# A change to a kernel

A Trainium2 kernel in raw Bass. Each change is traced through the code before it is run; then its result is given, and at the end why.

## The inputs

From the reference program:

~~~python
kernel_name = 'mk_conv_seq_d2_conv_nchw512_r4_034d18'
~~~

The reference program's inputs, by name, type and shape:

~~~text
x: float32 [32, 128, 32, 32]
L0_conv_W_theta: float32 [64, 128]
L0_conv_b_theta: float32 [64]
L0_conv_W_phi: float32 [64, 128]
L0_conv_b_phi: float32 [64]
L0_conv_W_fuse: float32 [128, 128]
L0_conv_b_fuse: float32 [128]
L1_conv_gn_w: float32 [128]
L1_conv_gn_b: float32 [128]
L1_conv_q_w: float32 [128, 128]
L1_conv_q_b: float32 [128]
L1_conv_k_w: float32 [128, 128]
L1_conv_k_b: float32 [128]
L1_conv_v_w: float32 [128, 128]
L1_conv_v_b: float32 [128]
L1_conv_p_w: float32 [128, 128]
L1_conv_p_b: float32 [128]
~~~

## The kernel

This version passes the check below. Parts that the changes do not touch are left out, as marked.

~~~python
from contextlib import ExitStack
import concourse.bass as bass
from concourse import mybir
F32 = mybir.dt.float32
F32R = mybir.dt.float32r
F16 = mybir.dt.float16
ALU = mybir.AluOpType
ACT = mybir.ActivationFunctionType
AX = mybir.AxisListType
C = 128
D = 64
P = 128
HALF = 512
EPS = 1e-5
GROUPS = 32
SLOTS = 16
PHASE = 8
GROUP = 4
# ... lines 19 to 27 stand in the diff
STAGE = {name: n % STAGES for n, name in enumerate(UNITS[s] for s in range(SLOTS) if UNITS[s][0] in "vw")}
H_SLOT = 2
# ... lines 30 to 35 stand in the diff
                   ident_in, group_avg_in, y):
    NB, _, N = x.shape
    KB = N // P
    assert N == PHASE * P == 2 * HALF and NB >= 5
    def tile_at(g):
        i, s = divmod(g, SLOTS)
        return int(0 <= i < NB) if s < PHASE else int(1 <= i <= NB)
# ... lines 43 to 51 stand in the diff
        if name in ("tp0", "tp1", "v0", "v1"):
            return int(-1 <= i <= NB - 2)
        if name in ("v2", "v3"):
            return int(0 <= i < NB)
        return int(name is not None and 1 <= i <= NB)
    def tp_at(g):
        return int(UNITS.get(g % SLOTS) in ("tp0", "tp1") and unit_at(g))
    def direct_at(g):
        return int(UNITS[g % SLOTS][0] in "tqk" and unit_at(g))
    def values_at(g):
        return int(UNITS[g % SLOTS][0] in "vw" and unit_at(g))
    def gn1_at(g):
        return int(UNITS.get(g % SLOTS) == "gn1" and unit_at(g))
    def h_at(g):
        i, s = divmod(g, SLOTS)
        return int(s == H_SLOT and 1 <= i <= NB)
# ... lines 68 to 73 stand in the diff
        return int(group_at(g - OUT_LAG + 3) and (g - OUT_LAG) % SLOTS >= PHASE)
    def before(what, i, s):
        if isinstance(i, int):
            return sum(what(g) for g in range(-SLOTS, SLOTS * i + s))
        at2, at3 = before(what, 2, s), before(what, 3, s)
        per = at3 - at2
        off = at2 - 2 * per
        return i * per + off if off >= 0 else i * per - (-off)
    def here(what, i, s):
        return bool(what(SLOTS * (i if isinstance(i, int) else 2) + s))
    def or_none(value):
        return max(value, 0) if isinstance(value, int) else value
# ... lines 86 to 94 stand in the diff
            return ctx.enter_context(nc.sbuf_tensor(name, shape, dt))
        def ps(name, shape):
            return ctx.enter_context(nc.psum_tensor(name, shape, F32))
        def sem(name):
            return ctx.enter_context(nc.semaphore(name))
# ... lines 100 to 106 stand in the diff
        w_q = sb("w_q", [C, C])
        w_k = sb("w_k", [C, C])
        p_t = sb("p_t", [C, C])
        v_n = sb("v_n", [C, C])
        w_pv = sb("w_pv", [C, C])
        w_hl = {n: sb(f"w_{n}_hl", [C, 2, C], F32R) for n in ("tp", "f", "q", "k", "pv")}
        xs = sb("xs", [C, N])
        xr = sb("xr", [C, N])
        x1 = sb("x1", [C, N])
        x1_res = sb("x1_res", [C, N])
        y_sb = sb("y_sb", [C, N])
        x_hi, x_lo = sb("x_hi", [C, N], F32R), sb("x_lo", [C, N], F32R)
        h = sb("h", [C, N])
        h_hi, h_lo = sb("h_hi", [C, N], F32R), sb("h_lo", [C, N], F32R)
# ... lines 121 to 135 stand in the diff
        s_ps = ps("s_ps", [P, 2, N])
        t_ps = [ps(f"t_ps{n}", [P, HALF]) for n in range(2)]
        o_ps = ps("o_ps", [C, HALF])
        m_ps = ps("m_ps", [C, HALF])
        def first_units(i):
            return isinstance(i, int) and i == -1
# ... lines 142 to 144 left out
        s_wload = sem("other_weights_loaded")
        s_const = sem("constants_set")
        s_scaled = sem("weights_scaled")
        s_wpv = sem("w_pv_product")
        s_wpv_sb = sem("w_pv_copied")
        s_whi = sem("weights_hi")
# ... lines 151 to 159 stand in the diff
        s_prob = sem("prob_ready")
# ... lines 161 to 170 stand in the diff
        s_evac = sem("unit_taken_by_act")
        s_theta = sem("theta_hi_ready")
        s_direct = sem("unit_hi_lo_ready")
# ... lines 174 to 178 left out
        s_xsplit = sem("x_split")
        s_stats = sem("bn_stats_ready")
        s_mv = sem("mean_var_ready")
        s_dev, s_dev2 = sem("dev_ready"), sem("dev2_ready")
# ... lines 183 to 186 left out
        s_carrier = sem("pool_wait_carrier")
        s_h = sem("h_split")
        block = ctx.enter_context(nc.Block())
# ... lines 190 to 196 stand in the diff
            for dst, src in LOADS0:
                sp.dma_start(dst, src).then_inc(s_wload0, 16)
            for dst, src in LOADS:
                sp.dma_start(dst, src).then_inc(s_wload, 16)
            def batch(t, b):
                return t[b] if isinstance(b, int) else t[bass.ds(b, 1)].rearrange("a c n -> c (a n)")
            def transposes(i, s):
# ... lines 204 to 232 stand in the diff
                half = int(UNITS[s][-1])
                cols = slice(half * HALF, (half + 1) * HALF)
                sp.wait_ge(s_direct, before(direct_at, i, s) + 1)
                sp.dma_start(phi2[0:D, :, cols].bitcast(F32), phi2[D:C, :, cols].bitcast(F32)).then_inc(s_phi, 16)
# ... lines 237 to 242 left out
            iterations(sp, body, first=-1)
            for half in range(2):
                sp.wait_ge(s_store[half], 16 * NB)
# ... lines 246 to 251 stand in the diff
                return mm
            def transposes(i, s, half):
                if not here(turned_at, i, s - T_LAG):
# ... lines 255 to 261 stand in the diff
                    mm = pe.transpose(t_ps[half][:, b * P:(b + 1) * P],
                                      e[:, (s - T_LAG) % 4, kb * P:(kb + 1) * P], ident[:, :])
                mm.then_inc(s_tr, 1)
            def scores(i, s, half):
                if not here(tile_at, i, s):
                    return
                n = before(tile_at, i, s)
                if half == 0:
                    pe.wait_ge(s_exp, or_none(n - 1))
# ... lines 271 to 281 left out
                else:
                    mm = product(out, [(q_hi[:, qs], k_hi[:, ks]), (q_hi[:, qs], k_lo[:, ks]),
                                       (q_lo[:, qs], k_hi[:, ks])])
                if half == 1:
                    mm.then_inc(s_scores, 1)
            def values(i, s):
                quarter = (s - PV_LAG) % GROUP
                first = s - PV_LAG - quarter
                if not here(tile_at, i, first):
                    return
# ... lines 292 to 298 stand in the diff
                        pe.wait_ge(s_split, before(values_at, i, 14))
# ... lines 300 to 322 stand in the diff
                elif name == "gn2":
                    pe.wait_ge(s_dev2, before(gn1_at, i, s))
                    mm = pe.matmul(out[:, 0:1], group_avg[:, :], dev2[:, :], start=True, stop=True)
                else:
                    part = int(name[-1])
                    half = part // 2 if name[0] in "vw" else part
                    if name[0] in "tv":
                        pe.wait_ge(s_xsplit, 2 * before(x_at, i, s) - 1 + half)
                        hi, lo, w = x_hi, x_lo, w_hl["tp" if name[0] == "t" else "f"]
                    else:
                        pe.wait_ge(s_h, 2 * before(h_at, i, s) - 1 + half)
                        hi, lo, w = h_hi, h_lo, w_hl[{"k": "k", "q": "q", "w": "pv"}[name[0]]]
                    if name[0] in "vw":
                        for b in range(2):
# ... lines 337 to 339 left out
                            mm = pe.matmul(out[:, 2 * b * C:(2 * b + 1) * C], lo[:, px], w[:, 0, :],
                                           start=False, stop=True)
                    else:
                        px = slice(half * HALF, (half + 1) * HALF)
                        mm = product(out[:, :], [(w[:, 0, :], hi[:, px]), (w[:, 0, :], lo[:, px]),
                                                  (w[:, 1, :], hi[:, px])])
                mm.then_inc(s_unit, 1)
            def body(i):
                for s in range(SLOTS):
                    transposes(i, s, 0)
# ... lines 350 to 355 stand in the diff
            pe.wait_ge(s_wload, 16 * len(LOADS))
# ... lines 357 to 362 stand in the diff
        @block.scalar
        def _(act):
            act.wait_ge(s_wload0, 16 * len(LOADS0))
            nc.scalar.activation(w_tp[:, 0:D], w_tp[:, 0:D], ACT.Copy, scale=D ** -0.5).then_inc(s_scaled, 1)
            nc.scalar.activation(vec_ready[0:D, 0:1], vec[0:D, B_TP:B_TP + 1], ACT.Copy,
                                 scale=D ** -0.5).then_inc(s_scaled, 1)
            nc.scalar.activation(vec_ready[D:C, 0:1], vec[D:C, B_TP:B_TP + 1], ACT.Copy).then_inc(s_scaled, 1)
            act.wait_ge(s_scaled, 3)
            def take_hi(i, s, half):
# ... lines 372 to 391 stand in the diff
                name, src = UNITS[s], bank(i, s)
                act.wait_ge(s_unit, before(unit_at, i, s) + 1)
                if name == "gn1":
                    nc.scalar.activation(gmv[:, :], src[:, 0:2], ACT.Copy).then_inc(s_evac, 1)
                    return
                if name == "gn2":
                    nc.scalar.activation(gvar[:, :], src[:, 0:1], ACT.Identity,
                                         bias=gmv[:, 1:2]).then_inc(s_evac, 1)
                    return
                if name[0] == "t":
                    act.wait_ge(s_scores, before(tile_at, i, PHASE))
                    cols = slice(int(name[-1]) * HALF, (int(name[-1]) + 1) * HALF)
                    nc.scalar.activation(theta2[0:D, cols], src[0:D, :], ACT.Identity,
                                         bias=vec_ready[0:D, 0:1]).then_inc(s_theta, 1)
                    nc.scalar.activation(phi2[D:C, 0, cols], src[D:C, :], ACT.Identity,
# ... lines 407 to 419 stand in the diff
                    act.wait_ge(s_gn, before(h_at, i, s) + 1)
                    act.wait_ge(s_unit, before(unit_at, i, 0))
                    nc.scalar.activation(h_hi[:, :], x1[:, :], ACT.Identity, scale=gn_a[:, 0:1],
                                         bias=gn_b[:, 0:1]).then_inc(s_hhi, 1)
                if here(x_at, i, s):
                    act.wait_ge(s_xs, 16 * (before(x_at, i, s) + 1))
                    act.wait_ge(s_unit, before(unit_at, i, 4))
                    nc.scalar.activation(x_hi[:, :], xs[:, :], ACT.Copy).then_inc(s_xhi, 1)
            def exponentials(i, s):
                s = s - 1
                if not here(tile_at, i, s):
# ... lines 431 to 448 stand in the diff
            act.wait_ge(s_wload, 16 * len(LOADS))
            nc.scalar.activation(w_q[:, :], w_q[:, :], ACT.Copy, scale=C ** -0.5).then_inc(s_scaled, 1)
            nc.scalar.activation(vec_ready[:, 1:2], vec[:, B_Q:B_Q + 1], ACT.Copy,
                                 scale=C ** -0.5).then_inc(s_scaled, 1)
            act.wait_ge(s_wpv, 1)
            nc.scalar.activation(w_pv[:, :], o_ps[:, 0:C], ACT.Copy).then_inc(s_wpv_sb, 1)
# ... lines 455 to 460 stand in the diff
            def split_weights(n):
                name, w = SPLITS[n]
                nc.vector.tensor_copy(w_hl[name][:, 0, :], w[:, :]).then_inc(s_whi, 1)
                dve.wait_ge(s_whi, n + 1)
                nc.vector.tensor_tensor(w_hl[name][:, 1, :], w[:, :], w_hl[name][:, 0, :].bitcast(F32),
                                        ALU.subtract).then_inc(s_weights, 1)
            dve.wait_ge(s_scaled, 1)
# ... lines 468 to 473 stand in the diff
                    return
# ... lines 475 to 520 stand in the diff
                half = (s - OUT_LAG) // GROUP % 2
                n = before(out0_at, i, s)
                dve.wait_ge(s_out, before(group_at, i, s - OUT_LAG) + 1)
                nc.vector.bn_stats(stats[:, half, :], x1[:, half * HALF:(half + 1) * HALF]).then_inc(s_stats, 1)
# ... lines 525 to 529 left out
            def unit_lo(i, s):
# ... lines 531 to 533 left out
                name, src = UNITS[s % SLOTS], bank(i, s)
                cols = slice(int(name[-1]) * HALF, (int(name[-1]) + 1) * HALF)
                if name[0] == "t":
                    dve.wait_ge(s_theta, before(tp_at, i, s) + 1)
                    nc.vector.scalar_tensor_tensor(out=theta2[D:C, cols], in0=src[0:D, :],
# ... lines 539 to 555 stand in the diff
                    take_lo(i, s, 0)
# ... lines 557 to 598 stand in the diff
                    pool.wait_ge(s_evac, before(unit_at, i, s) + 1)
                    nc.gpsimd.tensor_tensor(dev[:, :], mean_var[:, 0:1], gmv[:, 0:1], ALU.subtract).then_inc(s_dev, 1)
                    pool.wait_ge(s_dev, n + 1)
                    nc.gpsimd.tensor_tensor(dev2[:, :], dev[:, :], dev[:, :], ALU.mult).then_inc(s_dev2, 1)
                if UNITS.get(s) == "gn2" and here(unit_at, i, s):
                    n = before(h_at, i, 0)
                    pool.wait_ge(s_evac, before(unit_at, i, s) + 1)
                    scaled(gvar_eps[:, :], gvar[:, :], EPS, 1.0, ALU.add, ALU.mult).then_inc(s_veps, 1)
# ... lines 607 to 609 left out
                    nc.gpsimd.tensor_tensor(gn_a[:, :], rstd[:, :], vec[:, GN_W:GN_W + 1], ALU.mult).then_inc(s_gna, 1)
# ... lines 611 to 613 left out
                    nc.gpsimd.tensor_tensor(gn_b[:, :], vec[:, GN_B:GN_B + 1], gn_t[:, :],
                                            ALU.subtract).then_inc(s_gn, 1)
            def inputs_lo(i, s):
                if here(h_at, i, s):
                    n = before(h_at, i, s)
                    pool.wait_ge(s_gn, n + 1)
                    scaled(h[:, :], x1[:, :], gn_a[:, 0:1], gn_b[:, 0:1], ALU.mult,
                                            ALU.add).then_inc(s_h32, 1)
                if s in H_LO_SLOTS and here(h_at, i, H_SLOT):
                    half = H_LO_SLOTS.index(s)
# ... lines 624 to 635 stand in the diff
                name = UNITS[(s - 1) % SLOTS]
                n = before(values_at, i, s - 1)
                total, part = (stage[:, STAGE[name], :, t, :] for t in range(2))
                pool.wait_ge(s_evac, before(unit_at, i, s - 1) + 1)
                nc.gpsimd.tensor_tensor(total, total, part, ALU.add).then_inc(s_sum, 1)
                pool.wait_ge(s_pv, before(group_at, i, 0) if name[0] == "w"
                             else before(group_at, i, PHASE if s > PHASE else -PHASE))
                values = (v_hi[1], v_lo[1]) if name[0] == "w" else (v_hi[0], v_lo[0])
                hi, lo = (v[:, 2 * int(name[-1]):2 * int(name[-1]) + 2, :] for v in values)
# ... lines 645 to 647 left out
                rest(lo, total, hi, s_split)
            def body(i):
                for s in range(SLOTS):
                    normalise(i, s)
# ... lines 652 to 658 stand in the diff
           L1_conv_v_b, L1_conv_p_w, L1_conv_p_b):
    import numpy as np
# ... lines 661 to 684 left out
~~~

## The check

Each version is built for the chip and then run in the instruction-level simulator with its race detector on. The run must end, and the outputs must be finite and agree with the reference within bounds. A version can fail by a data race, a semaphore race, a deadlock, NaN or inf, wrong values, a read of memory that it has not written, or a refusal by the build. The simulator fills memory that was never written with NaN and refuses most reads of bytes that still belong to an earlier tile.

## Change 1, to the kernel above

~~~diff
--- before.py
+++ after.py
@@ -19,9 +19,11 @@
 T_LAG = 3
 PV_LAG = 7
 OUT_LAG = 11
-CROSSED = 0
-CAST_LAG = 5
 E_SCALE = 32768.0
+V_TOP = 16384.0
+BOUND_MIN = 1e-20
+NORM_MAX = 64.0
+CROSSED = (0,)
 UNITS = {0: "gn1", 1: "gn2", 2: "v2", 3: "v3", 4: "k0", 5: "k1", 6: "q0", 7: "w0", 8: "q1",
          9: "tp0", 10: "w1", 11: "tp1", 12: "w2", 13: "w3", 14: "v0", 15: "v1"}
 STAGES = 4
@@ -30,6 +32,11 @@
 H_LO_SLOTS = (3, 4)
 X_SLOT = 7
 X_LO_SLOTS = (8, 10)
+XS_SLOT = 11
+XR_SLOT = 6
+RES_SLOTS = (5, 9)
+BOUND_SLOT = 1
+SCALE_SLOT = 12
 INS = ["x", "w_theta_t", "w_phi_t", "w_fuse_t", "q_w_t", "k_w_t", "p_w_t", "v_w", "vectors", "ident", "group_avg"]
 B_TP, B_FUSE, B_Q, B_K, B_V, B_P, GN_W, GN_B = range(8)
 def attention_pair(nc: bass.Bass, x, w_theta_t, w_phi_t, w_fuse_t, q_w_t, k_w_t, p_w_t, v_w, vectors,
@@ -43,9 +50,9 @@
     def group_at(g):
         return int(g % GROUP == GROUP - 1 and tile_at(g))
     def crossed_at(g):
-        return int(tile_at(g) and g % GROUP == CROSSED)
+        return int(tile_at(g) and g % GROUP in CROSSED)
     def turned_at(g):
-        return int(tile_at(g) and g % GROUP != CROSSED)
+        return int(tile_at(g) and g % GROUP not in CROSSED)
     def unit_at(g):
         i, s = divmod(g, SLOTS)
         name = UNITS.get(s)
@@ -68,6 +75,17 @@
     def x_at(g):
         i, s = divmod(g, SLOTS)
         return int(s == X_SLOT and -1 <= i <= NB - 2)
+    def xs_at(g):
+        i, s = divmod(g, SLOTS)
+        return int(s == XS_SLOT and -1 <= i <= NB - 3)
+    def bound_at(g):
+        i, s = divmod(g, SLOTS)
+        return int(s == BOUND_SLOT and -1 <= i <= NB - 2)
+    def xr_at(g):
+        i, s = divmod(g, SLOTS)
+        return int(s == XR_SLOT and 0 <= i < NB)
+    def layer1_at(g):
+        return int(g % SLOTS >= PHASE and tile_at(g))
     def out0_at(g):
         return int(group_at(g - OUT_LAG + 3) and (g - OUT_LAG) % SLOTS < PHASE)
     def out1_at(g):
@@ -86,9 +104,9 @@
     def iterations(eng, body, first):
         for i in range(first, 2):
             body(i)
-        with eng.Fori(2, NB - 1) as i:
+        with eng.Fori(2, NB - 2) as i:
             body(i)
-        for i in (NB - 1, NB, NB + 1):
+        for i in (NB - 2, NB - 1, NB, NB + 1):
             body(i)
     with ExitStack() as ctx:
         def sb(name, shape, dt=F32):
@@ -100,7 +118,7 @@
         ident = sb("ident_sb", [P, P])
         group_avg = sb("group_avg_sb", [P, P])
         vec = sb("vec", [C, 8])
-        vec_ready = sb("vec_ready", [C, 3])
+        vec_ready = sb("vec_ready", [C, 5])
         neg_half = sb("neg_half", [C, 1])
         w_tp = sb("w_tp", [C, C])
         w_f = sb("w_f", [C, C])
@@ -121,15 +139,23 @@
         stage = sb("stage", [P, STAGES, 2, 2, C])
         theta2 = sb("theta2", [C, N], F32R)
         phi2 = sb("phi2", [C, 2, N], F32R)
-        q_hi, q_lo = sb("q_hi", [C, N], F32R), sb("q_lo", [C, N], F32R)
-        k_hi, k_lo = sb("k_hi", [C, N], F32R), sb("k_lo", [C, N], F32R)
-        v_hi = [sb(f"v_hi{n}", [P, KB, C], F32R) for n in range(2)]
-        v_lo = [sb(f"v_lo{n}", [P, KB, C], F32R) for n in range(2)]
+        q_hi, q_lo = sb("q_hi", [C, N], F16), sb("q_lo", [C, N], F16)
+        k_hi, k_lo = sb("k_hi", [C, N], F16), sb("k_lo", [C, N], F16)
+        v_hi = [sb(f"v_hi{n}", [P, KB, C], F16) for n in range(2)]
+        v_lo = [sb(f"v_lo{n}", [P, KB, C], F16) for n in range(2)]
         e = sb("e", [P, 4, N])
-        et = [sb(f"et{n}", [P, 2, KB, HALF], F32R) for n in range(2)]
-        pair = sb("pair", [P, 2, N], F16)
-        pair_t = sb("pair_t", [P, 2 * KB, P], F16)
+        et = [sb(f"et{n}", [P, GROUP, 2 * KB, P], F16) for n in range(2)]
+        pair = sb("pair", [P, len(CROSSED), 2, N], F16)
+        rden_e = sb("rden_e", [P, 4])
+        neg_raw = sb("neg_raw", [P, 4])
         neg_max, den, rden = sb("neg_max", [P, 4]), sb("den", [P, 4]), sb("rden", [P, 4])
+        ones = sb("ones", [C, P])
+        w_max, h_abs, h_max = sb("w_max", [C, 4]), sb("h_abs", [C, 2]), sb("h_max", [C, 1])
+        bound_in, bound1 = sb("bound_in", [C, 5]), sb("bound1", [P, 5])
+        sum1, clamped1, scale1 = sb("sum1", [P, 3]), sb("clamped1", [P, 3]), sb("scale1", [P, 3])
+        exp_scale, out_scale = sb("exp_scale", [P, 1]), [sb(f"out_scale{n}", [P, 1]) for n in range(2)]
+        x_max, x_bound = sb("x_max", [C, 1]), sb("x_bound", [C, 1])
+        clamped0, scale0 = sb("clamped0", [P, 1]), sb("scale0", [P, 1])
         stats, mean_var, gmv = sb("stats", [C, 2, 6]), sb("mean_var", [C, 2]), sb("gmv", [C, 2])
         dev, dev2, gvar, gvar_eps, rstd = (sb(n, [C, 1]) for n in ("dev", "dev2", "gvar", "gvar_eps", "rstd"))
         gn_a, gn_t, gn_b = (sb(n, [C, 1]) for n in ("gn_a", "gn_t", "gn_b"))
@@ -151,9 +177,11 @@
         s_weights = sem("weights_split")
         s_xs = sem("xs_loaded")
         s_xr = sem("xr_loaded")
-        s_copy = [sem(f"x1_res_copied{n}") for n in range(2)]
+        s_xr_bias = sem("xr_with_bias")
+        s_copy = [sem(f"x1_res_ready{n}") for n in range(2)]
         s_store = [sem(f"y_stored{n}") for n in range(2)]
         s_scores = sem("scores_ready")
+        s_raw = sem("neg_raw_ready")
         s_max = sem("neg_max_ready")
         s_exp = sem("exp_ready")
         s_rden = sem("rden_ready")
@@ -161,10 +189,18 @@
         s_tr = sem("transposed")
         s_thi = sem("et_hi_ready")
         s_tlo = sem("et_lo_ready")
+        s_rden_e = sem("rden_e_ready")
         s_pair_hi = sem("pair_hi_ready")
         s_pair = sem("pair_ready")
-        s_pair_t = sem("pair_transposed")
-        s_cast = sem("pair_cast")
+        s_pair_t = [sem(f"pair_transposed{n}") for n in range(len(CROSSED))]
+        s_w_max, s_h_abs, s_h_max = sem("w_max_ready"), sem("h_abs_ready"), sem("h_max_ready")
+        s_b_abs, s_bound_in = sem("biases_abs_ready"), sem("layer1_bound_terms")
+        s_bound1_ps, s_bound1 = sem("layer1_bound_product"), sem("layer1_bound_copied")
+        s_sum1, s_clamped1, s_scale1 = sem("layer1_bound_sum"), sem("layer1_bound_clamped"), sem("layer1_scales")
+        s_const1, s_w_scaled = sem("layer1_constants"), sem("layer1_weights_scaled")
+        s_xmax, s_xbound = sem("x_max_ready"), sem("x_bound_term")
+        s_bound0_ps, s_clamped0, s_scale0 = sem("layer0_bound_product"), sem("layer0_bound"), sem("layer0_scale")
+        s_oscale0 = sem("layer0_out_scale")
         s_pv = sem("value_product_ready")
         s_out = sem("output_taken")
         s_unit = sem("unit_ready")
@@ -190,7 +226,7 @@
         LOADS0 = ((w_tp[:, 0:D], w_theta_t), (w_tp[:, D:C], w_phi_t), (vec[:, :], vectors), (w_f[:, :], w_fuse_t))
         LOADS = ((ident[:, :], ident_in), (p_t[:, :], p_w_t), (v_n[:, :], v_w), (w_q[:, :], q_w_t),
                  (w_k[:, :], k_w_t), (group_avg[:, :], group_avg_in))
-        SPLITS = (("tp", w_tp), ("f", w_f), ("q", w_q), ("k", w_k), ("pv", w_pv))
+        SPLITS = (("tp", w_tp), ("f", w_f), ("pv", w_pv), ("q", w_q), ("k", w_k))
         @block.sync
         def _(sp):
             sp.dma_start(xs[:, :], x[0]).then_inc(s_xs, 16)
@@ -204,29 +240,27 @@
                 t = s - T_LAG
                 if not here(crossed_at, i, t):
                     return
-                n = before(crossed_at, i, t)
-                sp.wait_ge(s_pair, n + 1)
+                r = CROSSED.index(t % GROUP)
+                sp.wait_ge(s_pair, before(crossed_at, i, t) + 1)
                 sp.sem_inc(s_carrier)
-                sp.wait_ge(s_cast, n)
+                sp.wait_ge(s_pv, or_none(before(group_at, i, t - t % GROUP) - 1))
                 sp.sem_inc(s_carrier)
-                sp.dma_start_transpose(pair_t[:, :, :], pair[:, :, :].rearrange("q a n -> q (a n)")).then_inc(s_pair_t, 16)
+                sp.dma_start_transpose(et[t // GROUP % 2][:, t % GROUP, :, :],
+                                       pair[:, r, :, :].rearrange("q a n -> q (a n)")).then_inc(s_pair_t[r], 16)
             def image_loads(i, s):
                 if s == 0 and here(out0_at, i, OUT_LAG):
                     sp.wait_ge(s_out, before(group_at, i, -PHASE))
                     sp.dma_start(xr[:, :], batch(x, i)).then_inc(s_xr, 16)
-                if s == 1 and here(x_at, i, X_SLOT) and not first_units(i):
-                    sp.wait_ge(s_xsplit, 2 * before(x_at, i, 0))
-                    sp.dma_start(xs[:, :], batch(x, i + 1)).then_inc(s_xs, 16)
+                if here(xs_at, i, s):
+                    sp.wait_ge(s_xsplit, 2 * before(x_at, i, s))
+                    sp.dma_start(xs[:, :], batch(x, i + 2)).then_inc(s_xs, 16)
             def outputs(i, s):
-                if s not in (OUT_LAG - PHASE, OUT_LAG - PHASE + GROUP):
+                if s not in (OUT_LAG - PHASE, OUT_LAG - PHASE + GROUP) or not here(out1_at, i, s):
                     return
                 half = s // GROUP
                 cols = slice(half * HALF, (half + 1) * HALF)
                 sp.wait_ge(s_out, before(group_at, i, s + 1 - OUT_LAG + 3))
-                if here(out1_at, i, s):
-                    sp.dma_start(batch(y, i - 2)[:, cols], y_sb[:, cols]).then_inc(s_store[half], 16)
-                if here(h_at, i, H_SLOT):
-                    sp.dma_start(x1_res[:, cols], x1[:, cols]).then_inc(s_copy[half], 16)
+                sp.dma_start(batch(y, i - 2)[:, cols], y_sb[:, cols]).then_inc(s_store[half], 16)
             def phi_copies(i, s):
                 if UNITS[s][0] != "t" or not here(tp_at, i, s):
                     return
@@ -246,6 +280,7 @@
         @block.tensor
         def _(pe):
             pe.wait_ge(s_weights, 2)
+            pe.wait_ge(s_const, 2)
             def product(out, terms, start=True, stop=True):
                 for n, (lhs_t, rhs) in enumerate(terms):
                     mm = pe.matmul(out, lhs_t, rhs, start=start and n == 0, stop=stop and n == len(terms) - 1)
@@ -255,7 +290,7 @@
                     return
                 n = before(turned_at, i, s - T_LAG)
                 if half == 0:
-                    pe.wait_ge(s_prob, before(tile_at, i, s - T_LAG) + 1)
+                    pe.wait_ge(s_prob, n + 1)
                 pe.wait_ge(s_tlo, or_none(2 * n - 1 + half))
                 for b in range(GROUP):
                     kb = GROUP * half + b
@@ -292,7 +327,8 @@
                 layer = int(first % SLOTS >= PHASE)
                 if quarter == 0:
                     pe.wait_ge(s_tlo, 2 * before(turned_at, i, first + GROUP))
-                    pe.wait_ge(s_cast, before(crossed_at, i, first + GROUP))
+                    for r in range(len(CROSSED)):
+                        pe.wait_ge(s_pair_t[r], 16 * before(group_at, i, first) + 16)
                     if s == PV_LAG:
                         pe.wait_ge(s_split, before(values_at, i, 4))
                     if s == PV_LAG + PHASE:
@@ -300,23 +336,34 @@
                     pe.wait_ge(s_out, before(group_at, i, first))
                 g = first // GROUP % 2
                 for kb in (2 * quarter, 2 * quarter + 1):
-                    mm = product(o_ps[:, :], [(v_hi[layer][:, kb, :], et[g][:, 0, kb, :]),
-                                              (v_lo[layer][:, kb, :], et[g][:, 0, kb, :]),
-                                              (v_hi[layer][:, kb, :], et[g][:, 1, kb, :])],
+                    mm = product(o_ps[:, :], [(v_hi[layer][:, kb, :], et[g][:, :, kb, :]),
+                                              (v_lo[layer][:, kb, :], et[g][:, :, kb, :]),
+                                              (v_hi[layer][:, kb, :], et[g][:, :, KB + kb, :])],
                                  start=kb == 0, stop=kb == KB - 1)
                 if quarter == 3:
                     mm.then_inc(s_pv, 1)
+            def bound(i, s):
+                if not here(bound_at, i, s):
+                    return
+                pe.wait_ge(s_evac, before(unit_at, i, s))
+                pe.wait_ge(s_direct, before(direct_at, i, s))
+                pe.wait_ge(s_xbound, before(bound_at, i, s) + 1)
+                if here(unit_at, i, s):
+                    pe.wait_ge(s_dev2, before(gn1_at, i, s))
+                pe.matmul(m_ps[:, 1:2], ones[:, :], x_bound[:, :], start=True, stop=True).then_inc(s_bound0_ps, 1)
             def unit(i, s):
                 if not here(unit_at, i, s):
                     return
                 name = UNITS[s]
                 out = bank(i, s)
                 if first_units(i):
+                    pe.wait_ge(s_clamped0, before(bound_at, i, s))
                     pe.wait_ge(s_evac, or_none(before(unit_at, i, s) - 1))
                     pe.wait_ge(s_direct, or_none(before(unit_at, i, s) - 1))
                 else:
                     pe.wait_ge(s_evac, before(unit_at, i, s))
                     pe.wait_ge(s_direct, before(direct_at, i, s))
+                    pe.wait_ge(s_clamped0, before(bound_at, i, s))
                 if name == "gn1":
                     pe.wait_ge(s_mv, before(gn1_at, i, s) + 1)
                     mm = pe.matmul(out[:, 0:2], group_avg[:, :], mean_var[:, :], start=True, stop=True)
@@ -350,6 +397,7 @@
                     transposes(i, s, 1)
                     scores(i, s, 0)
                     scores(i, s, 1)
+                    bound(i, s)
                     unit(i, s)
                     values(i, s)
             body(-1)
@@ -357,6 +405,11 @@
             pe.wait_ge(s_evac, before(unit_at, 0, 0))
             pe.matmul(o_ps[:, 0:C], v_n[:, :], p_t[:, :], start=True, stop=True)
             pe.matmul(o_ps[:, C:C + 1], p_t[:, :], vec[:, B_V:B_V + 1], start=True, stop=True).then_inc(s_wpv, 1)
+            pe.wait_ge(s_scaled, 6)
+            pe.wait_ge(s_bound_in, 3)
+            pe.wait_ge(s_b_abs, 2)
+            pe.matmul(o_ps[:, 2 * C:2 * C + 5], ones[:, :], bound_in[:, :], start=True, stop=True).then_inc(s_bound1_ps, 1)
+            pe.wait_ge(s_bound1, 1)
             body(0)
             pe.wait_ge(s_weights, len(SPLITS))
             iterations(pe, body, first=1)
@@ -372,20 +425,21 @@
                 t = s - T_LAG
                 if not here(turned_at, i, t):
                     return
-                if half == 0 and t % GROUP == CROSSED + 1:
-                    act.wait_ge(s_pv, or_none(before(group_at, i, t) - 1))
+                if half == 0:
+                    act.wait_ge(s_pv, or_none(before(group_at, i, t - t % GROUP) - 1))
                 act.wait_ge(s_tr, 2 * before(turned_at, i, t) + 1 + half)
-                cols = slice(t % GROUP * P, (t % GROUP + 1) * P)
-                nc.scalar.activation(et[t // GROUP % 2][:, 0, GROUP * half:GROUP * (half + 1), cols],
+                nc.scalar.activation(et[t // GROUP % 2][:, t % GROUP, GROUP * half:GROUP * (half + 1), :],
                                      t_ps[half][:, :].rearrange("k (b q) -> k b q", b=GROUP),
                                      ACT.Copy).then_inc(s_thi, 1)
             def pair_hi(i, s):
-                t = s - T_LAG
+                t = s - 2
                 if not here(crossed_at, i, t):
                     return
-                act.wait_ge(s_prob, before(tile_at, i, t) + 1)
-                act.wait_ge(s_pair_t, 16 * before(crossed_at, i, t))
-                nc.scalar.activation(pair[:, 0, :], e[:, t % 4, :], ACT.Copy).then_inc(s_pair_hi, 1)
+                r = CROSSED.index(t % GROUP)
+                act.wait_ge(s_rden_e, before(crossed_at, i, t) + 1)
+                act.wait_ge(s_pair_t[r], 16 * before(group_at, i, t - t % GROUP))
+                nc.scalar.activation(pair[:, r, 0, :], e[:, t % 4, :], ACT.Identity,
+                                     scale=rden_e[:, t % 4:t % 4 + 1]).then_inc(s_pair_hi, 1)
             def take_unit(i, s):
                 if not here(unit_at, i, s):
                     return
@@ -407,13 +461,15 @@
                                          bias=vec_ready[D:C, 0:1]).then_inc(s_evac, 1)
                 elif name[0] in "vw":
                     act.wait_ge(s_split, or_none(before(values_at, i, s) + 1 - STAGES))
+                    if name[0] == "v":
+                        act.wait_ge(s_scale0, before(bound_at, i, 0 if s < SCALE_SLOT else s))
                     nc.scalar.activation(stage[:, STAGE[name], :, :, :],
-                                         src[:, :].rearrange("p (b t c) -> p b t c", b=2, t=2),
-                                         ACT.Copy).then_inc(s_evac, 1)
+                                         src[:, :].rearrange("p (b t c) -> p b t c", b=2, t=2), ACT.Identity,
+                                         scale=scale0[:, 0:1] if name[0] == "v" else scale1[:, 2:3]).then_inc(s_evac, 1)
                 else:
                     act.wait_ge(s_scores, before(tile_at, i, 0))
                     cols = slice(int(name[-1]) * HALF, (int(name[-1]) + 1) * HALF)
-                    hi, bias = (q_hi, vec_ready[:, 1:2]) if name[0] == "q" else (k_hi, vec[:, B_K:B_K + 1])
+                    hi, bias = (q_hi, vec_ready[:, 3:4]) if name[0] == "q" else (k_hi, vec_ready[:, 4:5])
                     nc.scalar.activation(hi[:, cols], src[:, :], ACT.Identity, bias=bias).then_inc(s_evac, 1)
             def inputs_hi(i, s):
                 if here(h_at, i, s):
@@ -431,18 +487,20 @@
                     return
                 n = before(tile_at, i, s)
                 act.wait_ge(s_max, n + 1)
-                if s % GROUP == CROSSED:
-                    act.wait_ge(s_pair, before(crossed_at, i, s))
+                if s % GROUP in CROSSED:
+                    act.wait_ge(s_pair, before(crossed_at, i, s - GROUP + 1))
                 else:
                     act.wait_ge(s_tr, 2 * before(turned_at, i, s - GROUP + 1))
-                nc.scalar.activation(e[:, s % 4, :], s_ps[:, s % 2, :], ACT.Exp, bias=neg_max[:, s % 4:s % 4 + 1],
+                scale = exp_scale[:, 0:1] if s % SLOTS >= PHASE else 1.0
+                nc.scalar.activation(e[:, s % 4, :], s_ps[:, s % 2, :], ACT.Exp, scale=scale,
+                                     bias=neg_max[:, s % 4:s % 4 + 1],
                                      accum_out=den[:, s % 4:s % 4 + 1]).then_inc(s_exp, 1)
             def body(i):
                 for s in range(SLOTS):
                     take_hi(i, s, 0)
                     take_hi(i, s, 1)
+                    exponentials(i, s)
                     pair_hi(i, s)
-                    exponentials(i, s)
                     take_unit(i, s)
                     inputs_hi(i, s)
             body(-1)
@@ -455,6 +513,8 @@
             nc.scalar.activation(vec_ready[:, 2:3], o_ps[:, C:C + 1], ACT.Identity,
                                  bias=vec[:, B_P:B_P + 1]).then_inc(s_scaled, 1)
             act.wait_ge(s_scaled, 6)
+            act.wait_ge(s_const1, 2)
+            act.wait_ge(s_w_scaled, 4)
             iterations(act, body, first=0)
         @block.vector
         def _(dve):
@@ -468,6 +528,17 @@
             split_weights(0)
             dve.wait_ge(s_wload0, 16 * len(LOADS0))
             split_weights(1)
+            def largest(to, of):
+                nc.vector.tensor_reduce(to, of, AX.X, ALU.max, apply_absolute_value=True).then_inc(s_w_max, 1)
+            def absolute(to, of, sem):
+                nc.vector.scalar_tensor_tensor(out=to, in0=of, scalar=-1.0, in1=of, op0=ALU.mult,
+                                               op1=ALU.max).then_inc(sem, 1)
+            largest(w_max[:, 3:4], w_f[:, :])
+            absolute(h_abs[:, :], vec[:, GN_W:GN_B + 1], s_h_abs)
+            dve.wait_ge(s_h_abs, 1)
+            nc.vector.scalar_tensor_tensor(out=h_max[:, :], in0=h_abs[:, 0:1], scalar=NORM_MAX, in1=h_abs[:, 1:2],
+                                           op0=ALU.mult, op1=ALU.add).then_inc(s_h_max, 1)
+            dve.wait_ge(s_h_max, 1)
             dve.wait_ge(s_scaled, 3)
             def reciprocal(i, s):
                 if not here(tile_at, i, s - 2):
@@ -475,46 +546,60 @@
                 dve.wait_ge(s_exp, before(tile_at, i, s - 2) + 1)
                 c = (s - 2) % 4
                 nc.vector.reciprocal(rden[:, c:c + 1], den[:, c:c + 1]).then_inc(s_rden, 1)
+                if here(crossed_at, i, s - 2):
+                    dve.wait_ge(s_rden, before(tile_at, i, s - 2) + 1)
+                    nc.vector.tensor_scalar(rden_e[:, c:c + 1], rden[:, c:c + 1], E_SCALE, None,
+                                            ALU.mult).then_inc(s_rden_e, 1)
             def take_lo(i, s, half):
                 t = s - T_LAG
                 if half == 0 and here(crossed_at, i, t):
+                    r = CROSSED.index(t % GROUP)
                     dve.wait_ge(s_pair_hi, before(crossed_at, i, t) + 1)
-                    nc.vector.tensor_tensor(pair[:, 1, :], e[:, t % 4, :], pair[:, 0, :],
-                                            ALU.subtract).then_inc(s_pair, 1)
+                    nc.vector.scalar_tensor_tensor(out=pair[:, r, 1, :], in0=e[:, t % 4, :],
+                                                   scalar=rden_e[:, t % 4:t % 4 + 1], in1=pair[:, r, 0, :],
+                                                   op0=ALU.mult, op1=ALU.subtract).then_inc(s_pair, 1)
                 if not here(turned_at, i, t):
                     return
                 dve.wait_ge(s_thi, 2 * before(turned_at, i, t) + 1 + half)
-                blocks, cols = slice(GROUP * half, GROUP * (half + 1)), slice(t % GROUP * P, (t % GROUP + 1) * P)
-                g = t // GROUP % 2
-                nc.vector.tensor_tensor(et[g][:, 1, blocks, cols],
+                tile = et[t // GROUP % 2][:, t % GROUP, :, :]
+                nc.vector.tensor_tensor(tile[:, KB + GROUP * half:KB + GROUP * (half + 1), :],
                                         t_ps[half][:, :].rearrange("k (b q) -> k b q", b=GROUP),
-                                        et[g][:, 0, blocks, cols].bitcast(F32), ALU.subtract).then_inc(s_tlo, 1)
+                                        tile[:, GROUP * half:GROUP * (half + 1), :], ALU.subtract).then_inc(s_tlo, 1)
             def maxima(i, s):
                 s = s - 1
                 if not here(tile_at, i, s):
                     return
                 dve.wait_ge(s_scores, before(tile_at, i, s) + 1)
-                nc.vector.tensor_reduce(neg_max[:, s % 4:s % 4 + 1], s_ps[:, s % 2, :], AX.X, ALU.max,
-                                        negate=True).then_inc(s_max, 1)
+                c = s % 4
+                if not here(layer1_at, i, s):
+                    nc.vector.tensor_reduce(neg_max[:, c:c + 1], s_ps[:, s % 2, :], AX.X, ALU.max,
+                                            negate=True).then_inc(s_max, 1)
+                    return
+                nc.vector.tensor_reduce(neg_raw[:, c:c + 1], s_ps[:, s % 2, :], AX.X, ALU.max,
+                                        negate=True).then_inc(s_raw, 1)
+                dve.wait_ge(s_raw, before(layer1_at, i, s) + 1)
+                nc.vector.tensor_scalar(neg_max[:, c:c + 1], neg_raw[:, c:c + 1], exp_scale[:, 0:1], None,
+                                        ALU.mult).then_inc(s_max, 1)
             def outputs(i, s):
                 first = s - OUT_LAG
                 half = first // GROUP % 2
                 cols = slice(half * HALF, (half + 1) * HALF)
                 if here(out0_at, i, s):
                     dve.wait_ge(s_pv, before(group_at, i, first) + 1)
-                    dve.wait_ge(s_xr, i * 16 + 16)
+                    dve.wait_ge(s_xr_bias, before(xr_at, i, s))
+                    dve.wait_ge(s_oscale0, before(xr_at, i, s))
                     dve.wait_ge(s_h, 2 * before(h_at, i, s))
                     dve.wait_ge(s_hhi, before(h_at, i, s))
-                    dve.wait_ge(s_copy[half], 16 * before(h_at, i, s))
-                    nc.vector.scalar_tensor_tensor(out=x1[:, cols], in0=o_ps[:, :], scalar=vec[:, B_FUSE:B_FUSE + 1],
-                                                   in1=xr[:, cols], op0=ALU.add, op1=ALU.add).then_inc(s_out, 1)
+                    dve.wait_ge(s_copy[half], before(h_at, i, s))
+                    nc.vector.scalar_tensor_tensor(out=x1[:, cols], in0=o_ps[:, :], scalar=out_scale[0][:, 0:1],
+                                                   in1=xr[:, cols], op0=ALU.mult, op1=ALU.add).then_inc(s_out, 1)
                 if here(out1_at, i, s):
                     dve.wait_ge(s_pv, before(group_at, i, first) + 1)
                     n = before(lambda g: out1_at(g) and (g - OUT_LAG) // GROUP % 2 == half, i, s)
-                    dve.wait_ge(s_copy[half], 16 * (n + 1))
+                    dve.wait_ge(s_copy[half], n + 1)
                     dve.wait_ge(s_store[half], 16 * n)
-                    nc.vector.scalar_tensor_tensor(out=y_sb[:, cols], in0=o_ps[:, :], scalar=vec_ready[:, 2:3],
-                                                   in1=x1_res[:, cols], op0=ALU.add, op1=ALU.add).then_inc(s_out, 1)
+                    nc.vector.scalar_tensor_tensor(out=y_sb[:, cols], in0=o_ps[:, :], scalar=out_scale[1][:, 0:1],
+                                                   in1=x1_res[:, cols], op0=ALU.mult, op1=ALU.add).then_inc(s_out, 1)
             def statistics(i, s):
                 if not here(out0_at, i, s):
                     return
@@ -539,17 +624,45 @@
                                                    scalar=vec_ready[0:D, 0:1], in1=theta2[0:D, cols].bitcast(F32),
                                                    op0=ALU.add, op1=ALU.subtract)
                     hi, lo, bias, rows = phi2[D:C, 0, cols], phi2[D:C, 1, cols], vec_ready[D:C, 0:1], slice(D, C)
+                    hi_read = hi.bitcast(F32)
                 elif name[0] == "q":
-                    hi, lo, bias, rows = q_hi[:, cols], q_lo[:, cols], vec_ready[:, 1:2], slice(0, C)
+                    hi, lo, bias, rows = q_hi[:, cols], q_lo[:, cols], vec_ready[:, 3:4], slice(0, C)
+                    hi_read = hi
                 else:
-                    hi, lo, bias, rows = k_hi[:, cols], k_lo[:, cols], vec[:, B_K:B_K + 1], slice(0, C)
+                    hi, lo, bias, rows = k_hi[:, cols], k_lo[:, cols], vec_ready[:, 4:5], slice(0, C)
+                    hi_read = hi
                 dve.wait_ge(s_evac, before(unit_at, i, s) + 1)
-                nc.vector.scalar_tensor_tensor(out=lo, in0=src[rows, :], scalar=bias, in1=hi.bitcast(F32),
+                nc.vector.scalar_tensor_tensor(out=lo, in0=src[rows, :], scalar=bias, in1=hi_read,
                                                op0=ALU.add, op1=ALU.subtract).then_inc(s_direct, 1)
+            def values_scale(i, s):
+                n = before(bound_at, i, 0)
+                if s == 0 and here(xr_at, i, XR_SLOT):
+                    dve.wait_ge(s_clamped0, n)
+                    nc.vector.tensor_scalar(out_scale[0][:, :], clamped0[:, :], 1 / E_SCALE, None,
+                                            ALU.mult).then_inc(s_oscale0, 1)
+                if s == 0 and here(bound_at, i, BOUND_SLOT):
+                    dve.wait_ge(s_xs, 16 * (n + 1))
+                    nc.vector.tensor_reduce(x_max[:, :], xs[:, :], AX.X, ALU.max,
+                                            apply_absolute_value=True).then_inc(s_xmax, 1)
+                    dve.wait_ge(s_xmax, n + 1)
+                    dve.wait_ge(s_bound0_ps, n)
+                    nc.vector.tensor_tensor(x_bound[:, :], x_max[:, :], w_max[:, 3:4], ALU.mult).then_inc(s_xbound, 1)
+                if s == BOUND_SLOT + 1 and here(bound_at, i, BOUND_SLOT):
+                    dve.wait_ge(s_bound0_ps, n + 1)
+                    if here(unit_at, i, BOUND_SLOT):
+                        dve.wait_ge(s_evac, before(unit_at, i, BOUND_SLOT) + 1)
+                    dve.wait_ge(s_oscale0, before(xr_at, i, s if isinstance(i, int) and i < 0 else SLOTS))
+                    nc.vector.tensor_scalar(clamped0[:, :], m_ps[:, 1:2], BOUND_MIN, 1 / V_TOP, ALU.max,
+                                            ALU.mult).then_inc(s_clamped0, 1)
+                if s == SCALE_SLOT and here(bound_at, i, BOUND_SLOT):
+                    dve.wait_ge(s_clamped0, n + 1)
+                    dve.wait_ge(s_evac, before(unit_at, i, 4))
+                    nc.vector.reciprocal(scale0[:, :], clamped0[:, :]).then_inc(s_scale0, 1)
             def body(i):
                 for s in range(SLOTS):
                     reciprocal(i, s)
                     maxima(i, s)
+                    values_scale(i, s)
                     unit_lo(i, s)
                     outputs(i, s)
                     statistics(i, s)
@@ -557,42 +670,73 @@
                     aggregate(i, s)
                     take_lo(i, s, 1)
             body(-1)
-            dve.wait_ge(s_scaled, 4)
+            dve.wait_ge(s_scaled, 5)
+            dve.wait_ge(s_wload, 16 * len(LOADS))
+            largest(w_max[:, 0:1], w_q[:, :])
+            largest(w_max[:, 1:2], w_k[:, :])
+            absolute(bound_in[:, 3:4], vec_ready[:, 1:2], s_b_abs)
+            absolute(bound_in[:, 4:5], vec[:, B_K:B_K + 1], s_b_abs)
+            dve.wait_ge(s_wpv_sb, 1)
             split_weights(2)
-            dve.wait_ge(s_wload, 16 * len(LOADS))
+            largest(w_max[:, 2:3], w_pv[:, :])
+            dve.wait_ge(s_w_max, 4)
+            for n in range(3):
+                nc.vector.tensor_tensor(bound_in[:, n:n + 1], w_max[:, n:n + 1], h_max[:, :],
+                                        ALU.mult).then_inc(s_bound_in, 1)
+            dve.wait_ge(s_bound1_ps, 1)
+            nc.vector.tensor_copy(bound1[:, :], o_ps[:, 2 * C:2 * C + 5]).then_inc(s_bound1, 1)
+            dve.wait_ge(s_bound1, 1)
+            nc.vector.tensor_tensor(sum1[:, 0:2], bound1[:, 0:2], bound1[:, 3:5], ALU.add).then_inc(s_sum1, 1)
+            nc.vector.tensor_copy(sum1[:, 2:3], bound1[:, 2:3]).then_inc(s_sum1, 1)
+            dve.wait_ge(s_sum1, 2)
+            nc.vector.tensor_scalar(clamped1[:, :], sum1[:, :], BOUND_MIN, 1 / V_TOP, ALU.max,
+                                    ALU.mult).then_inc(s_clamped1, 1)
+            dve.wait_ge(s_clamped1, 1)
+            nc.vector.reciprocal(scale1[:, :], clamped1[:, :]).then_inc(s_scale1, 1)
+            nc.vector.tensor_tensor(exp_scale[:, :], clamped1[:, 0:1], clamped1[:, 1:2], ALU.mult).then_inc(s_const1, 1)
+            nc.vector.tensor_scalar(out_scale[1][:, :], clamped1[:, 2:3], 1 / E_SCALE, None,
+                                    ALU.mult).then_inc(s_const1, 1)
+            dve.wait_ge(s_scale1, 1)
+            dve.wait_ge(s_const1, 2)
+            for n, to, of in ((0, w_q[:, :], w_q[:, :]), (1, w_k[:, :], w_k[:, :]),
+                              (0, vec_ready[:, 3:4], vec_ready[:, 1:2]), (1, vec_ready[:, 4:5], vec[:, B_K:B_K + 1])):
+                nc.vector.tensor_scalar(to, of, scale1[:, n:n + 1], None, ALU.mult).then_inc(s_w_scaled, 1)
+            dve.wait_ge(s_w_scaled, 4)
             split_weights(3)
-            dve.wait_ge(s_wpv_sb, 1)
             split_weights(4)
             dve.wait_ge(s_scaled, 6)
             iterations(dve, body, first=0)
         @block.gpsimd
         def _(pool):
             nc.gpsimd.memset(neg_half[:, :], -0.5).then_inc(s_const, 1)
-            pool.wait_ge(s_const, 1)
+            nc.gpsimd.memset(ones[:, :], 1.0).then_inc(s_const, 1)
+            pool.wait_ge(s_const, 2)
             pool.wait_ge(s_wload0, 16 * len(LOADS0))
             def scaled(*args):
                 pool.sem_inc(s_carrier)
                 return nc.gpsimd.tensor_scalar(*args)
             def normalise(i, s):
-                if not here(tile_at, i, s - 2):
+                if not here(turned_at, i, s - 2):
                     return
                 pool.wait_ge(s_rden, before(tile_at, i, s - 2) + 1)
                 c = (s - 2) % 4
-                by = E_SCALE if c == CROSSED else 1.0
-                scaled(e[:, c, :], e[:, c, :], rden[:, c:c + 1], by, ALU.mult, ALU.mult).then_inc(s_prob, 1)
-            def cast(i, s):
-                t = s - CAST_LAG
-                if not here(crossed_at, i, t):
-                    return
-                pool.wait_ge(s_pair_t, 16 * before(crossed_at, i, t) + 16)
-                pool.wait_ge(s_pv, or_none(before(group_at, i, t) - 1))
-                cols = slice(t % GROUP * P, (t % GROUP + 1) * P)
-                scaled(et[t // GROUP % 2][:, :, :, cols].rearrange("k a b q -> k (a b) q"), pair_t[:, :, :],
-                       1 / E_SCALE, 1.0, ALU.mult, ALU.mult).then_inc(s_cast, 1)
+                scaled(e[:, c, :], e[:, c, :], rden[:, c:c + 1], E_SCALE, ALU.mult,
+                                        ALU.mult).then_inc(s_prob, 1)
+            def residuals(i, s):
+                if here(xr_at, i, s):
+                    n = before(xr_at, i, s)
+                    pool.wait_ge(s_xr, 16 * (n + 1))
+                    scaled(xr[:, :], xr[:, :], 1.0, vec[:, B_FUSE:B_FUSE + 1], ALU.mult, ALU.add).then_inc(s_xr_bias, 1)
+                if s in RES_SLOTS and here(h_at, i, H_SLOT):
+                    half = RES_SLOTS.index(s)
+                    cols = slice(half * HALF, (half + 1) * HALF)
+                    pool.wait_ge(s_out, before(group_at, i, OUT_LAG - PHASE + GROUP * half + 1 - OUT_LAG + 3))
+                    scaled(x1_res[:, cols], x1[:, cols], 1.0, vec_ready[:, 2:3], ALU.mult,
+                           ALU.add).then_inc(s_copy[half], 1)
             def rounded(out, in_, sem):
                 scaled(out, in_, 1.0, 1.0, ALU.mult, ALU.mult).then_inc(sem, 1)
             def rest(out, in_, hi, sem):
-                nc.gpsimd.tensor_tensor(out, in_, hi.bitcast(F32), ALU.subtract).then_inc(sem, 1)
+                nc.gpsimd.tensor_tensor(out, in_, hi, ALU.subtract).then_inc(sem, 1)
             def group_norm(i, s):
                 if UNITS.get(s) == "gn1" and here(unit_at, i, s):
                     n = before(h_at, i, 0)
@@ -624,12 +768,12 @@
                     cols = slice(half * HALF, (half + 1) * HALF)
                     pool.wait_ge(s_h32, before(h_at, i, s))
                     pool.wait_ge(s_hhi, before(h_at, i, s))
-                    rest(h_lo[:, cols], h[:, cols], h_hi[:, cols], s_h)
+                    rest(h_lo[:, cols], h[:, cols], h_hi[:, cols].bitcast(F32), s_h)
                 if s in X_LO_SLOTS and here(x_at, i, X_SLOT):
                     half = X_LO_SLOTS.index(s)
                     cols = slice(half * HALF, (half + 1) * HALF)
                     pool.wait_ge(s_xhi, before(x_at, i, s))
-                    rest(x_lo[:, cols], xs[:, cols], x_hi[:, cols], s_xsplit)
+                    rest(x_lo[:, cols], xs[:, cols], x_hi[:, cols].bitcast(F32), s_xsplit)
             def split_values(i, s):
                 if not here(values_at, i, s - 1):
                     return
@@ -652,7 +796,7 @@
                     inputs_lo(i, s)
                     split_values(i, s)
                     group_norm(i, s)
-                    cast(i, s)
+                    residuals(i, s)
             iterations(pool, body, first=-1)
 def kernel(x, L0_conv_W_theta, L0_conv_b_theta, L0_conv_W_phi, L0_conv_b_phi, L0_conv_W_fuse, L0_conv_b_fuse,
            L1_conv_gn_w, L1_conv_gn_b, L1_conv_q_w, L1_conv_q_b, L1_conv_k_w, L1_conv_k_b, L1_conv_v_w,
~~~

### Trace

1. Hunks, in order.
 - Constants: `CROSSED` becomes a tuple; bound and residual slots are added.
 - Counters `xs_at`, `bound_at`, `xr_at` and `layer1_at` are added. The dynamic loop ends at NB-2.
 - Tensors: q, k, v and `et` go to F16. `pair` gains a leading index and `pair_t` goes. Small scale tensors arrive, and `vec_ready` grows to 5 columns.
 - Semaphores: `s_cast` goes, `s_pair_t` is a list, and the bound and scale semaphores are added.
 - `SPLITS` is reordered, with pv at index 2.
 - SP: the transpose writes `et` directly, `xs` is prefetched at slot 11, and the `x1_res` DMA goes.
 - PE: `bound` writes `m_ps[:, 1:2]`. PV reads `et[g][:, :, kb, :]`. A prelude product writes `o_ps[:, 256:261]`.
 - ACT: `pair_hi` moves to s-2, and exp and the value evacuation take scales.
 - DVE: bounds, reciprocals, the `neg_raw` path and the output scales.
 - Pool: normalises turned tiles only; `residuals` replaces `cast`.

2. Counts under the dynamic loop. `here` samples i=2, and `before` takes its slope from i=2 to 3. With NB=5, `xs_at` holds for i<=2 and the loop runs i=2 alone, so it is right. `bound_at` and `x_at` hold for i<=3, so a slope of 1 is right at every slot. `before(xr_at, i, SLOTS)` needs i=3<5, which holds. `before(xs_at, ...)`, whose slope would be wrong at NB=5, is never called.

3. `xs` load and new reader. At i=-1, slot 0, DVE waits `s_xs` 16 and reduces `xs` (x[0]). SP at slot 11 waits only `s_xsplit` 2, which ACT and Pool can produce without DVE's reduction. Can the DMA overwrite `xs` under the reduction? At slot 9 SP's `phi_copies` first waits `s_direct` 1, and that increment comes from DVE's `unit_lo`, issued after the reduction on a strict FIFO engine. The body line that calls it is left out, but tp0's copy belongs to slot 9. The order holds. For general i, the slot-0 wait is 16*(i+2), against 1+(i+1) loads.

4. `w_max[:, 3:4]` is written by `largest` and read in `values_scale` with no wait on `s_w_max`. Two later DVE results, `s_h_abs` 1 and `s_h_max` 1, are waited on between, and `s_xmax` after them. The Trainium skill calls DVE strict FIFO and says a same-engine read needs a semaphore or an intervening op; both are present.

5. `m_ps`. At i=1: gn1 writes columns 0:2. `bound` waits `s_evac` through gn1, `s_direct` and `s_dev2`, then writes column 1. gn2 writes column 0, which clears bits and not data. ACT reads column 0. DVE waits `s_evac` of gn2 before reading column 1, and v2 waits `s_clamped0`, whose count at slot 2 includes this bound. No two engines share the bank at once. At i=-1 and 0 no gn unit exists, and `here(unit_at, ...)` drops that wait. In the first iteration tp0 also waits `s_clamped0` 1.

6. Does this ring block? DVE slot 2 needs gn2's evacuation. That needs PE slot 1, which needs `s_xbound` (DVE slot 0) and `s_dev2` (Pool slot 0), and Pool needs gn1's evacuation (ACT slot 0). ACT's slot-1 exponential needs only DVE's slot-1 maximum. Every edge points to an earlier slot.

7. Scale lifetimes. The bound of iteration i describes x[i+1]. `clamped0` is written at slot 2 and `scale0` at slot 12, used by v0, v1 (slots 14, 15) and by v2, v3 (slots 2, 3 of i+1). ACT waits i+2 in both cases. The rewrite at slot 12 waits `s_evac` before slot 4. `out_scale[0]` is set at slot 0 of i+1 and used at slots 11 and 15, before the next slot 0.

8. Prelude. DVE waits `s_scaled` 5, so `w_q` and `vec_ready[:, 1:2]` are ready. `split_weights(2)` reads `w_pv` after `s_wpv_sb` 1. PE waits `s_scaled` 6, `s_bound_in` 3 and `s_b_abs` 2, then writes `o_ps` after ACT's last read; DVE copies, and PE waits `s_bound1` 1. ACT reaches scaled 6 without needing DVE's constants, so no cycle arises. body(0) uses only tp and f, covered by the two first splits.

9. `et` path. Group g reuses `et[g%2]` of group g-2. SP, and ACT at each turned tile, wait `s_pv` for the group count minus 1, which is group g-2. With one crossed tile per group, PE's `16 * before(group_at, i, first) + 16` matches the transposes issued. The removed `s_cast` wait protected `pair_t`, now gone. The transpose is 2-byte, SBUF destination, 128 partitions, [P, 16, 128] contiguous, single stream. The skill asks for 32-byte alignment; the slice starts are multiples of 4096, and the tensor base is the allocator's, not shown.

10. `pair` and `e`. `pair_hi` at slot t+2 waits `s_rden_e`; DVE produces that at slot t+2 from exp issued at ACT slot t+1, and `exponentials` now stands ahead, needing only the same slot's maxima. No cycle. `pair` reuse waits the previous transpose. Exp of tile t+4 waits `s_pair` before(crossed, t+1), which includes t, so `e` and `den` are free. `s_prob` now counts turned tiles only, and PE waits n+1 with the turned n.

11. Residuals. Pool at slot 5 of iteration i waits `s_out` for groups before 16i-4, hence out1 at slot 3, the last reader of `x1_res` half 0. DVE's out0 at slot 11 waits `s_copy[0]` i; out1 in i+1 waits n+1 = i. Slots 9, 15 and 7 match for half 1. Is `vec_ready[:, 2:3]` ready for Pool without `s_scaled`? DVE waits 6 before any `s_out`, and Pool waits `s_out`. `xr` is biased at slot 6 after its load, and the reload waits both outputs.

12. Values. Probabilities times 32768 stay below the F16 maximum. V is bounded by 16384; the norm bound 64 equals sqrt(4*1024), the largest normalised value in a group. Exp uses `scale = c_q*c_k`, and the maximum is multiplied by the same factor. `out_scale` undoes both V and E scales. A loose bound leaves q near units, where hi plus lo still give about 22 bits. PV operands are both F16, and 4*128 moving columns fill 512.

13. Space: `et` falls from 64 to 32 KiB per partition and q, k, v halve, so room grows. New instructions keep Pool off PSUM.

14. Weighing: no fault was reached. The riskiest new access is the slot-11 `xs` load against DVE's new reduction, closed by `sp.wait_ge(s_direct, before(direct_at, i, s) + 1)`. What remains is builder acceptance of the 3-D moving operand and of the direct transpose. The version is expected to pass.

Verdict before the run: it passes the check (chance of passing: 80 in 100).

### Result

The version passed the check. It also gave the right result on a Trainium2 chip.

## Why change 1 passed

A near version failed with a data race:

~~~text
PsumBankConflict: PSUM bank conflict (core 0): DVE READ(m_ps) and the earlier Activation READ(m_ps) both use PSUM bank 7, partitions 0-31, and nothing orders them: the earlier instruction is Activation instruction #48 and engine DVE is only synchronized with Activation instructions through #47.
Prior Instruction I-2903 : ACT Activation wait:S[unit_ready]>=12 out=[dt.float32@gvar_set:[[1, 128], [1, 1]]] in=[dt.float32@m_ps_set:[[512, 128], [1, 1]], dt.float32@gmv_set+1:[[2, 128], [1, 1]], 1, 0] func=ActivationFunctionType.Identity  update:S[unit_taken_by_act]++1
[cut]
~~~

From that version to this one:

~~~diff
--- before.py
+++ after.py
@@ -651,5 +651,5 @@
                     dve.wait_ge(s_bound0_ps, n + 1)
                     if here(unit_at, i, BOUND_SLOT):
-                        dve.wait_ge(s_unit, before(unit_at, i, BOUND_SLOT) + 1)
+                        dve.wait_ge(s_evac, before(unit_at, i, BOUND_SLOT) + 1)
                     dve.wait_ge(s_oscale0, before(xr_at, i, s if isinstance(i, int) and i < 0 else SLOTS))
                     nc.vector.tensor_scalar(clamped0[:, :], m_ps[:, 1:2], BOUND_MIN, 1 / V_TOP, ALU.max,
~~~

At slot 2 DVE reads `m_ps[:, 1:2]` for `clamped0`. At slot 1 ACT reads column 0 of `m_ps` to make `gvar` from gn2. Both reads fall in one bank. The Trainium skill states that two engines accessing one PSUM bank and quadrant at once collide, two reads included, even at disjoint columns.

The line that orders them is `dve.wait_ge(s_evac, before(unit_at, i, BOUND_SLOT) + 1)`, because ACT's read itself increments `s_evac`. In iteration 1 the target is 12: 4 units from i=-1, 6 from i=0, then gn1 and gn2.

The near version waited on `s_unit` for the same count. PE raises that semaphore when gn2's matmul ends, which is also what releases ACT, so both engines may read at once. Its message names the pair: the Activation waits `unit_ready>=12`, writes `gvar_set`, and DVE is synchronized only through #47, not #48. The semaphore name is the only difference between the two versions.

On the other side, v2 waits for `s_clamped0`, so PE does not write while DVE reads. The near version on a chip: not run.

The trace in hindsight. The forecast was right. Step 5 decided it: it names "DVE waits `s_evac` of gn2 before reading column 1", the exact line the near version lacked.

Step 6 is false in "needs only DVE's slot-1 maximum": for tile 0 the code also has `act.wait_ge(s_pair, ...)`. Its "Every edge points to an earlier slot" is false too: Pool's `dev2` at slot 0 waits for ACT's evacuation of gn1 at slot 0.

Step 10 is false in "needing only the same slot's maxima": `exponentials` also waits on `s_pair` or `s_tr`. Neither ring closes.

Step 2's aside that the slope of `before(xs_at, ...)` "would be wrong at NB=5" does not hold: the dynamic loop there runs i=2 alone, and `before` gives the exact count at i=2 whatever its slope. Nothing rested on it.

Step 5 rested on the left-out `bank`; the message confirms `m_ps` for gn2. Step 12's "leaves q near units" was a guess. The result settles builder acceptance, the transpose into `et`, and accuracy.

To carry over. When a change adds a read of a PSUM bank and quadrant that another engine also reads, check that the wait covers that engine's read, and not only the matmul whose semaphore releases both readers.
